# A change to a kernel

A Trainium2 kernel in raw Bass. Each change is traced through the code before it is run; then its result is given, and at the end why.

## The inputs

From the reference program:

~~~python
kernel_name = 'mk_gnn_resnorm_d1_gnn_r8_849a8b'
_drawn_inputs = setup_inputs
def setup_inputs(seed: int=0):
    np.random.seed(seed)
    _w = jnp.asarray
    def _rec_inputs():
        import jax
        import jax.numpy as jnp
        _gk = jax.random.key(seed)
        x = -0.0005121 + 1.001 * jax.random.normal(jax.random.fold_in(_gk, 1), (12500, 32), jnp.float32)
        src = jax.random.randint(jax.random.fold_in(_gk, 2), (400000,), 0, 12500, jnp.int32)
        dst = jax.random.randint(jax.random.fold_in(_gk, 3), (400000,), 0, 12500, jnp.int32)
        _o = jnp.argsort(dst, stable=True)
        src = src[_o]
        dst = dst[_o]
        edge_attr_32 = -9.77346e-05 + 0.999888 * jax.random.normal(jax.random.fold_in(_gk, 12), (400000, 32), jnp.float32)
        return (x, src, dst, edge_attr_32)
    x, src, dst, edge_attr_32 = _rec_inputs()
    def _L0_gnn_setup():
        import jax, jax.numpy as jnp
        import numpy as np
        N_NODES = 12500
        N_EDGES = 200000
        D = 32
        key = jax.random.key(seed)
        k1, k2, k3, k4, k5 = jax.random.split(key, 5)
        node_inputs = jax.random.normal(k1, (N_NODES, D), dtype=jnp.float32)
        edge_inputs = jax.random.normal(k2, (N_EDGES, D), dtype=jnp.float32)
        src = jax.random.randint(k3, (N_EDGES,), 0, N_NODES, dtype=jnp.int32)
        dst = jax.random.randint(k4, (N_EDGES,), 0, N_NODES, dtype=jnp.int32)
        lim = 1.0 / np.sqrt(D)
        W = jax.random.uniform(k5, (D, D), minval=-lim, maxval=lim, dtype=jnp.float32)
        b = jnp.zeros((D,), dtype=jnp.float32)
        eps = jnp.zeros((1,), dtype=jnp.float32)
        return {'node_inputs': node_inputs, 'edge_inputs': edge_inputs, 'src': src, 'dst': dst, 'W': W, 'b': b, 'eps': eps}
    _L0_gnn_all = _L0_gnn_setup()
    _L0_gnn_in = {k: v for k, v in _L0_gnn_all.items() if k in ('W', 'b', 'eps')}
    del _L0_gnn_all
    return {'x': x, 'src': src, 'dst': dst, 'edge_attr_32': edge_attr_32, 'L0_gnn_W': _L0_gnn_in['W'], 'L0_gnn_b': _L0_gnn_in['b'], 'L0_gnn_eps': _L0_gnn_in['eps']}
def setup_inputs(seed=0):
    import zlib
    import numpy as np
    out = dict(_drawn_inputs(seed))
    spreads = {'L0_gnn_b': (0.0, 0.708)}
    factors = {}
    for name, (base, spread) in spreads.items():
        noise = np.random.default_rng([zlib.crc32(name.encode()), seed]).standard_normal(out[name].shape)
        drawn = base * np.exp(spread * noise) if base else spread * noise
        out[name] = jnp.asarray(drawn.astype(out[name].dtype))
    for name, factor in factors.items():
        out[name] = (out[name] * factor).astype(out[name].dtype)
    return out
~~~

## The kernel

This version passes the check below. Lines that stand in the diff are not repeated here, as marked.

~~~python
# ... lines 1 to 9 stand in the diff
    TILES = 25
# ... lines 11 to 117 stand in the diff
        far_gathered = sem("far_gathered")
        far_sums = sem("far_sums")
        far_msgs = sem("far_msgs")
        far_step = sem("far_step")
        far_onehot = sem("far_onehot")
        far_win = sem("far_win")
# ... lines 124 to 158 stand in the diff
            with sp.If(reach >= WINDOW):
                with sp.Fori(0, BATCHES) as b:
                    sp.wait_ge(far_added, b * WINDOWS + 1)
                    sp.dma_start(index[0][:, :], one(src_v, b)).then_inc(far_loaded, 16)
                    sp.dma_start(msg[0][:, :], one(edge_v, b)).then_inc(far_loaded, 16)
            for g in range(OGROUPS):
                t = slice(g * OGROUP, (g + 1) * OGROUP)
                sp.wait_ge(out_ready, g + 1)
                sp.dma_start(out_v[:, t, :], y_sb[:, t, :]).then_inc(out_stored, 16)
            sp.wait_ge(out_stored, 16 * OGROUPS)
        @block.gpsimd
# ... lines 170 to 234 stand in the diff
                    iota[:, 0:WINDOW].rearrange("p (o w) -> p o w", o=1).to_broadcast([P, TILES, WINDOW]),
                    which.to_broadcast([P, TILES, WINDOW]), ALU.is_equal)
# ... lines 237 to 259 stand in the diff
            reach = dve.value_load(span_max[0:1, 0:1], min_val=0, max_val=NODES)
            dve.wait_ge(win_added, BATCHES)
            with dve.If(reach >= WINDOW):
                nc.vector.memset(far[:, :], 0.0).then_inc(far_added, 1)
                with dve.Fori(0, BATCHES) as b:
                    relb = rel[:, bass.ds(b, 1), :].rearrange("p o j -> p (o j)")
                    dve.wait_ge(far_gathered, b * (16 * TILES) + 16 * TILES)
                    dve.wait_ge(far_loaded, b * 32 + 32)
                    nc.vector.tensor_tensor(msg[0][:, :], rows[0][:, :], msg[0][:, :], ALU.add).then_inc(far_sums, 1)
                    nc.vector.tensor_scalar(far[:, :], relb, base_all[:, bass.ds(b, 1)], 1.0, ALU.add, ALU.add).then_inc(far_step, 1)
                    dve.wait_ge(far_step, b * (WINDOWS + 3) + 1)
                    nc.vector.scalar_tensor_tensor(far[:, :], relb, float(WINDOW), far[:, :], ALU.is_ge, ALU.mult).then_inc(far_step, 1)
                    dve.wait_ge(far_step, b * (WINDOWS + 3) + 2)
                    nc.vector.tensor_scalar(far[:, :], far[:, :], 1.0, None, ALU.subtract).then_inc(far_step, 1)
                    with dve.Fori(0, WINDOWS) as w:
                        dve.wait_ge(far_step, b * (WINDOWS + 3) + w + 3)
                        mark(0, far[:, :].rearrange("p (j o) -> p j o", o=1)).then_inc(far_onehot, 1)
# ... lines 277 to 284 stand in the diff
                t = slice(g * OGROUP, (g + 1) * OGROUP)
# ... lines 286 to 312 stand in the diff
                with act.Fori(0, BATCHES) as b:
                    act.wait_ge(far_sums, b + 1)
                    nc.scalar.activation(msg[0][:, :], msg[0][:, :], ACT.Relu).then_inc(far_msgs, 1)
            for g in range(OGROUPS):
                t = slice(g * OGROUP, (g + 1) * OGROUP)
                act.wait_ge(z_ready, g + 1)
                if g >= 2:
                    act.wait_ge(var_ready, g - 1)
                nc.scalar.activation(sq[g % 2][:, :, :], z_group(g), ACT.Square).then_inc(sq_ready, 1)
                act.wait_ge(var_ready, g + 1)
                nc.scalar.activation(rstd[:, t], var[:, t], ACT.Sqrt, bias=lneps[:, 0:1], scale=1.0 / D).then_inc(std_ready, 1)
# ... lines 324 to 331 stand in the diff
                    pe.wait_ge(x_copied, g - 1)
                for t in range(TGROUP):
                    last = nc.tensor.transpose(xT[g % 2][0:D, t * NP:(t + 1) * NP], x_sb[:, g * TGROUP + t, :],
                                               ident[0:NP, 0:NP])
# ... lines 336 to 350 stand in the diff
            with pe.If(reach >= WINDOW):
                with pe.Fori(0, BATCHES) as b:
                    with pe.Fori(0, WINDOWS) as w:
                        pe.wait_ge(far_msgs, b + 1)
# ... lines 355 to 375 stand in the diff
    out = nc.dram_tensor("out", list(x.shape), mb.dt.float32, kind="ExternalOutput").ap()
    gnn_kernel(nc, *args, out)
    r = run_bass_kernel_spmd(nc, [arrays], core_ids=[0])
    return r.results[0]["out"]
~~~

## The check

Each version is built for the chip and then run in the instruction-level simulator with its race detector on. The run must end, and the outputs must be finite and agree with the reference within bounds. A version can fail by a data race, a semaphore race, a deadlock, NaN or inf, wrong values, a read of memory that it has not written, or a refusal by the build. The simulator fills memory that was never written with NaN and refuses most reads of bytes that still belong to an earlier tile.

## Change 1, to the kernel above

~~~diff
--- before.py
+++ after.py
@@ -1,9 +1,13 @@
 import concourse.bass as bass
 from concourse import mybir
+from collections import namedtuple
 from contextlib import ExitStack
+Step = namedtuple("Step", "b slot use first pairs halves pair pair_slot pair_use")
 P = 128
-def gnn_kernel(nc, x, src, dst, edge, weight, bias, eps, out):
-    F32, I32 = mybir.dt.float32, mybir.dt.int32
+PARTS = 3
+FEATURES = 6
+def gnn_kernel(nc, x, src, dst, edge, weight, bias, eps, node_of, near_table, out):
+    F32, I32, BF16 = mybir.dt.float32, mybir.dt.int32, mybir.dt.bfloat16
     ALU, ACT, AX = mybir.AluOpType, mybir.ActivationFunctionType, mybir.AxisListType
     NODES, D = x.shape
     EDGES = src.shape[0]
@@ -11,107 +15,161 @@
     BATCH = P * TILES
     BATCHES = EDGES // BATCH
     RING = 4
-    PEEL = RING + (BATCHES - RING) % RING
-    ROUNDS = (BATCHES - PEEL) // RING
-    WINDOW = 192
+    PEEL, LAST = RING + 1, RING
+    ROUNDS = (BATCHES - PEEL - LAST) // RING
+    ROW = TILES * D
+    LOOK = 2
+    POOLED = TILES - LOOK
+    HALF = P * LOOK
+    COLS = 2 * HALF
+    BLOCKS = -(-NODES // P)
+    FULL = NODES // P
+    HALF_BLOCKS = BLOCKS // 2
+    BY_ACT = 28
+    BY_DVE = HALF_BLOCKS - BY_ACT
+    ACT_RING, DVE_RING, NEAR_RING = 4, 3, 2
+    WINDOW = 128
     WINDOWS = -(-NODES // WINDOW)
-    ROW = TILES * D
+    PAD = (WINDOWS + 1) * WINDOW
+    GROUPS = 3
+    SUMS = GROUPS * D
     NP = 125
     NT = NODES // NP
     TGROUP = 4
     OGROUP = 10
     OGROUPS = NT // OGROUP
     LN_EPS = 1e-5
-    assert EDGES == BATCH * BATCHES and NODES == NP * NT and PEEL + ROUNDS * RING == BATCHES
-    assert NT % TGROUP == 0 and NT % OGROUP == 0 and BATCHES <= P
+    assert EDGES == BATCH * BATCHES and PEEL + ROUNDS * RING + LAST == BATCHES and BATCHES <= P
+    assert NODES == NP * NT and NT % TGROUP == 0 and NT % OGROUP == 0 and SUMS + D == P
+    assert BATCHES % 2 == 1 and BLOCKS == 2 * HALF_BLOCKS
+    assert BY_ACT % ACT_RING == 0 and BY_ACT % NEAR_RING == 0 and BY_DVE % DVE_RING == 0
+    by_act = [(i + 1) * BY_ACT // HALF_BLOCKS > i * BY_ACT // HALF_BLOCKS for i in range(HALF_BLOCKS)]
+    assert by_act[-1]
     src_v = src.rearrange("(b p j) -> b p j", p=P, j=TILES)
+    src_rows = src.rearrange("(b e) -> b e", e=BATCH)
     dst_v = dst.rearrange("(b p j) -> p b j", p=P, j=TILES)
     dst_rows = dst.rearrange("(b e) -> b e", e=BATCH)
     edge_v = edge.rearrange("(b p j) f -> b p (j f)", p=P, j=TILES)
     x_v = x.rearrange("(p t) f -> p t f", t=NT)
+    x_blocks = x[0:FULL * P, :].rearrange("(b p) f -> p b f", p=P)
     out_v = out.rearrange("(p t) f -> p t f", t=NT)
     base_dram = nc.dram_tensor("base_dram", [1, BATCHES], F32, kind="Internal").ap()
+    feat_dram = nc.dram_tensor("feat_dram", [BATCHES - 1, FEATURES, HALF], BF16, kind="Internal").ap()
     ctx = ExitStack()
     with ctx:
         def sb(name, shape, dt=F32):
             return ctx.enter_context(nc.sbuf_tensor(name, shape, dt))
-        def ps(name, shape):
-            return ctx.enter_context(nc.psum_tensor(name, shape, F32))
+        def ps(name):
+            return ctx.enter_context(nc.psum_tensor(name, [P, 512], F32))
         def sem(name):
             return ctx.enter_context(nc.semaphore(name))
         index = [sb(f"index{s}", [P, TILES], I32) for s in range(RING)]
         rows = [sb(f"rows{s}", [P, ROW]) for s in range(RING)]
         msg = [sb(f"msg{s}", [P, ROW]) for s in range(RING)]
         onehot = [sb(f"onehot{s}", [P, TILES, WINDOW]) for s in range(2)]
-        win = [ps(f"win{s}", [P, 512]) for s in range(2)]
-        PAD = (WINDOWS + 1) * WINDOW
-        hT = sb("hT", [2 * D + 1, PAD])
-        aggT = hT[0:D, :]
+        win = [ps(f"win{s}") for s in range(2)]
+        parts = sb("parts", [P, BLOCKS, PARTS, D], BF16)
+        near = sb("near", [P, BLOCKS + 1, P], BF16)
+        nodes = sb("nodes", [P, BLOCKS])
+        feat = [sb(f"feat{s}", [P, 2, HALF], BF16) for s in range(2)]
+        look_act = [sb(f"look_act{s}", [P, COLS], BF16) for s in range(ACT_RING)]
+        look_dve = [sb(f"look_dve{s}", [P, COLS], BF16) for s in range(DVE_RING)]
+        found_sb = sb("found_sb", [PARTS * D, COLS])
+        add_parts = sb("add_parts", [PARTS * D, D])
+        near_ps = [ps(f"near_ps{s}") for s in range(NEAR_RING)]
+        src_ps = ps("src_ps")
+        found_ps = ps("found_ps")
+        back_ps = ps("back_ps")
+        aggX = sb("aggX", [P, PAD])
         x_sb = sb("x_sb", [NP, NT, D])
         rel = sb("rel", [P, BATCHES, TILES])
+        dst_sb = rel[:, :, :].bitcast(I32)
         base_all = sb("base_all", [P, BATCHES])
         base_row = sb("base_row", [1, BATCHES], I32)
         span_row = sb("span_row", [1, BATCHES])
         span_max = sb("span_max", [1, 1], I32)
-        dst_sb = sb("dst_sb", [P, BATCHES, TILES], I32)
-        dst_b = sb("dst_b", [BATCHES, BATCH], I32)
+        wb = sb("wb", [P, D])
+        bias_row = sb("bias_row", [1, OGROUP, D])
+        ones_row = sb("ones_row", [1, NP])
+        x_stage = aggX[:, 0:BLOCKS * D].rearrange("p (b f) -> p b f", f=D)
+        dst_b = onehot[0][0:BATCHES, :, :].rearrange("p j w -> p (j w)").bitcast(I32)
+        src_b = onehot[1][0:BATCHES - 1, :, :].rearrange("p j w -> p (j w)").bitcast(I32)
         dmin = sb("dmin", [BATCHES, 1])
         dmax = sb("dmax", [BATCHES, 1])
         base_i = sb("base_i", [BATCHES, 1], I32)
         span = sb("span", [BATCHES, 1])
+        hi_i, lo_i, sq_i, q_i, r_i = (sb(f"{n}_i", [BATCHES - 1, HALF], I32) for n in ("hi", "lo", "dsq", "q", "r"))
+        hi_f, lo_f = (sb(f"{n}_f", [BATCHES - 1, HALF]) for n in ("hi", "lo"))
+        feat_all = sb("feat_all", [BATCHES - 1, FEATURES, HALF], BF16)
         iota_sb = sb("iota_sb", [P, WINDOW], I32)
         lane_i = sb("lane_i", [P, 1], I32)
         lane = sb("lane", [P, 1])
         ident = sb("ident", [P, P])
-        eps_sb = sb("eps_sb", [D, 1])
-        scale = sb("scale", [D, 1])
-        w_sb = sb("w_sb", [D, D])
-        wb = sb("wb", [2 * D + 1, D])
-        wmean = sb("wmean", [2 * D + 1, 1])
+        scale = sb("scale", [P, 1])
+        w_rep = sb("w_rep", [D, P])
+        w_mean = sb("w_mean", [P, 1])
+        ident_c = sb("ident_c", [P, D])
+        bias_mean = sb("bias_mean", [1, 1])
         far = sb("far", [P, TILES])
+        passes_done = sb("passes_done", [1, 1])
         lneps = sb("lneps", [NP, 1])
-        passes_done = sb("passes_done", [1, 1])
-        iota = ps("iota", [P, 512])
-        xT = [ps(f"xT{s}", [P, 512]) for s in range(2)]
-        z = [ps(f"z{s}", [P, 512]) for s in range(2)]
+        iota = ps("iota")
+        xT = near_ps
+        z = near_ps
+        y_sb = x_sb
         var = sb("var", [NP, NT])
         rstd = sb("rstd", [NP, NT])
-        y_sb = x_sb
-        sq = [sb(f"sq{s}", [NP, OGROUP, D]) for s in range(2)]
+        sq = [onehot[s][0:NP, 0:OGROUP, 0:D] for s in range(2)]
         index_loaded = [sem(f"index_loaded{s}") for s in range(RING)]
         edges_loaded = [sem(f"edges_loaded{s}") for s in range(RING)]
         rows_gathered = [sem(f"rows_gathered{s}") for s in range(RING)]
+        first_gathered = sem("first_gathered")
+        gathers_started = sem("gathers_started")
         sums_ready = sem("sums_ready")
+        sums_step = sem("sums_step")
         msgs_ready = sem("msgs_ready")
         onehot_ready = sem("onehot_ready")
         win_ready = sem("win_ready")
         win_added = sem("win_added")
+        feat_loaded = [sem(f"feat_loaded{s}") for s in range(2)]
+        src_ready = sem("src_ready")
+        near_ready = sem("near_ready")
+        look_act_ready = sem("look_act_ready")
+        look_act_used = sem("look_act_used")
+        look_dve_ready = sem("look_dve_ready")
+        look_dve_used = sem("look_dve_used")
+        found_copied = sem("found_copied")
+        back_ready = sem("back_ready")
         dst_loaded = sem("dst_loaded")
+        src_loaded = sem("src_loaded")
         x_loaded = sem("x_loaded")
+        stage_cleared = sem("stage_cleared")
+        stage_loaded = sem("stage_loaded")
+        tables_loaded = sem("tables_loaded")
+        weights_loaded = sem("weights_loaded")
         small_loaded = sem("small_loaded")
+        hi_parts = sem("hi_parts")
+        parts_ready = sem("parts_ready")
+        feat_ready = sem("feat_ready")
+        feat_written = sem("feat_written")
         bases_ready = sem("bases_ready")
         base_written = sem("base_written")
         base_rows_loaded = sem("base_rows_loaded")
         base_all_loaded = sem("base_all_loaded")
-        gathers_started = sem("gathers_started")
         iota_ready = sem("iota_ready")
         ident_ready = sem("ident_ready")
         setup_step = sem("setup_step")
-        wT_ready = sem("wT_ready")
+        w_ready = sem("w_ready")
         wb_ready = sem("wb_ready")
-        bias_loaded = sem("bias_loaded")
         xT_ready = sem("xT_ready")
-        scale_ready = sem("scale_ready")
-        rel_ready = sem("rel_ready")
+        x_copied = sem("x_copied")
         span_ready = sem("span_ready")
-        h_started = sem("h_started")
-        x_copied = sem("x_copied")
         agg_ready = sem("agg_ready")
         z_ready = sem("z_ready")
-        ln_step = sem("ln_step")
         sq_ready = sem("sq_ready")
         var_ready = sem("var_ready")
         std_ready = sem("std_ready")
+        rstd_ready = sem("rstd_ready")
         out_ready = sem("out_ready")
         out_stored = sem("out_stored")
         far_loaded = sem("far_loaded")
@@ -124,35 +182,55 @@
         far_added = sem("far_added")
         block = ctx.enter_context(nc.Block())
         def batches(eng, step):
+            def at(b, rounds):
+                ahead = (b + 1) // 2
+                halves = (0, 1) if b == 0 else ((b - 1) % 2,) if b < BATCHES - 2 else ()
+                step(Step(b=rounds * RING + b, slot=b % RING, use=rounds + b // RING, first=b < RING,
+                          pairs=rounds * (RING // 2) + (b + 1) // 2, halves=halves,
+                          pair=rounds * (RING // 2) + ahead, pair_slot=ahead % 2, pair_use=rounds + ahead // 2))
             for b in range(PEEL):
-                step(b, b % RING, b // RING)
+                at(b, 0)
             with eng.Fori(0, ROUNDS) as i:
                 for u in range(RING):
-                    step(i * RING + (PEEL + u), (PEEL + u) % RING, i + (PEEL + u) // RING)
-        h_v = hT[:, 0:NODES].rearrange("f (p t) -> f t p", t=NT)
+                    at(PEEL + u, i)
+            for b in range(BATCHES - LAST, BATCHES):
+                at(b, 0)
+        def wait_count(eng, semaphore, count):
+            if not (isinstance(count, int) and count <= 0):
+                eng.wait_ge(semaphore, count)
+        aggX_v = aggX[:, 0:NODES].rearrange("f (p t) -> f t p", t=NT)
         def xT_group(g):
             return xT[g % 2][0:D, 0:TGROUP * NP].rearrange("f (t p) -> f t p", p=NP)
         def z_group(g):
             return z[g % 2][0:NP, 0:OGROUP * D].rearrange("p (t f) -> p t f", f=D)
         def one(ap3, b):
             return ap3[bass.ds(b, 1), :, :].rearrange("o p f -> (o p) f")
+        def feat_of(pair):
+            return feat_dram[bass.ds(pair * 2, 2), :, :].rearrange("h r c -> r h c")
         @block.sync
         def _(sp):
             sp.dma_start(index[0][:, :], src_v[0]).then_inc(index_loaded[0], 16)
-            sp.dma_start(dst_b[:, :], dst_rows).then_inc(dst_loaded, 16)
-            sp.dma_start(x_sb[:, :, :], x_v).then_inc(x_loaded, 16)
-            sp.dma_start(w_sb[:, :], weight).then_inc(small_loaded, 16)
-            sp.dma_start(eps_sb[:, :], eps.rearrange("(a b) -> a b", a=1).to_broadcast([D, 1])).then_inc(small_loaded, 16)
-            sp.dma_start(wb[2 * D:2 * D + 1, :], bias.rearrange("(a f) -> a f", a=1)).then_inc(bias_loaded, 16)
-            def load(b, slot, use):
-                first = isinstance(use, int) and use == 0
-                if not first:
-                    sp.wait_ge(rows_gathered[slot], use * (16 * TILES))
-                if not (first and slot == 0):
-                    sp.dma_start(index[slot][:, :], one(src_v, b)).then_inc(index_loaded[slot], 16)
-                if not first:
-                    sp.wait_ge(win_ready, b - RING + 1)
-                sp.dma_start(msg[slot][:, :], one(edge_v, b)).then_inc(edges_loaded[slot], 16)
+            k = (BATCHES - 1) // 16 * 16
+            sp.dma_start(src_b[0:k, :], src_rows[1:1 + k, :]).then_inc(src_loaded, 16)
+            sp.dma_start(src_b[k:, :], src_rows[1 + k:, :]).then_inc(src_loaded, 16)
+            sp.wait_ge(stage_cleared, 1)
+            sp.dma_start(near[0:FEATURES, :, :], near_table.bitcast(BF16).rearrange("r (b p) -> r b p", p=P)).then_inc(tables_loaded, 16)
+            sp.dma_start(nodes[:, :], node_of).then_inc(tables_loaded, 16)
+            sp.dma_start(x_stage[:, 0:FULL, :], x_blocks).then_inc(stage_loaded, 16)
+            sp.dma_start(x_stage[0:NODES - FULL * P, FULL, :], x[FULL * P:NODES, :]).then_inc(stage_loaded, 16)
+            def load(s):
+                if not s.first:
+                    sp.wait_ge(rows_gathered[s.slot], s.use * (16 * POOLED))
+                if not (s.first and s.slot == 0):
+                    sp.dma_start(index[s.slot][:, :], one(src_v, s.b)).then_inc(index_loaded[s.slot], 16)
+                if not s.first:
+                    sp.wait_ge(win_ready, s.b - RING + 1)
+                sp.dma_start(msg[s.slot][:, :], one(edge_v, s.b)).then_inc(edges_loaded[s.slot], 16)
+                if s.halves == (0,):
+                    if s.first:
+                        sp.wait_ge(feat_written, 16)
+                    wait_count(sp, found_copied, s.pair - 1)
+                    sp.dma_start(feat[s.pair_slot][0:FEATURES, :, :], feat_of(s.pair)).then_inc(feat_loaded[s.pair_slot], 16)
             batches(sp, load)
             sp.wait_ge(span_ready, 1)
             reach = sp.value_load(span_max[0:1, 0:1], min_val=0, max_val=NODES)
@@ -170,65 +248,94 @@
         def _(pool):
             nc.gpsimd.iota(iota_sb[:, :], pattern=[[1, WINDOW]], base=0, channel_multiplier=0).then_inc(iota_ready, 1)
             nc.gpsimd.iota(lane_i[:, :], pattern=[[0, 1]], base=0, channel_multiplier=1).then_inc(iota_ready, 1)
-            def gather_tiles(slot, done):
-                pool.sem_inc(gathers_started, 1)
-                for j in range(TILES):
+            def gather_tiles(slot, tiles, done):
+                for j in tiles:
                     pool.indirect_dma_start(
                         rows[slot][:, j * D:(j + 1) * D], None, x,
                         bass.IndirectOffsetOnAxis(index[slot][:, j:j + 1], 0)).then_inc(done, 16)
-            def gather(b, slot, use):
-                if not (isinstance(use, int) and use == 0):
-                    pool.wait_ge(sums_ready, b - RING + 1)
-                pool.wait_ge(index_loaded[slot], use * 16 + 16)
-                gather_tiles(slot, rows_gathered[slot])
+            def gather(s):
+                if not s.first:
+                    pool.wait_ge(sums_ready, s.b - RING + 1)
+                pool.wait_ge(index_loaded[s.slot], s.use * 16 + 16)
+                pool.sem_inc(gathers_started, 1)
+                gather_tiles(s.slot, range(POOLED), rows_gathered[s.slot])
+                if s.first and s.slot == 0:
+                    gather_tiles(s.slot, range(POOLED, TILES), first_gathered)
             batches(pool, gather)
             pool.wait_ge(span_ready, 1)
             reach = pool.value_load(span_max[0:1, 0:1], min_val=0, max_val=NODES)
             with pool.If(reach >= WINDOW):
                 with pool.Fori(0, BATCHES) as b:
                     pool.wait_ge(far_loaded, b * 32 + 32)
-                    gather_tiles(0, far_gathered)
+                    pool.sem_inc(gathers_started, 1)
+                    gather_tiles(0, range(TILES), far_gathered)
         @block.vector
         def _(dve):
             steps = [0]
-            def wait_own(ins):
+            def own(ins):
                 steps[0] += 1
                 ins.then_inc(setup_step, 1)
                 dve.wait_ge(setup_step, steps[0])
+            nc.vector.memset(feat[0][:, :, :].bitcast(F32), 0.0)
+            nc.vector.memset(feat[1][:, :, :].bitcast(F32), 0.0)
+            nc.vector.memset(near[:, :, :].bitcast(F32), 0.0)
+            nc.vector.memset(x_stage[:, FULL, :], 0.0).then_inc(stage_cleared, 1)
             dve.wait_ge(dst_loaded, 16)
-            nc.vector.tensor_reduce(dmin[:, :], dst_b[:, :], AX.X, ALU.min)
-            wait_own(nc.vector.tensor_reduce(dmax[:, :], dst_b[:, :], AX.X, ALU.max))
+            nc.vector.tensor_reduce(dmin[:, :], dst_b, AX.X, ALU.min)
+            own(nc.vector.tensor_reduce(dmax[:, :], dst_b, AX.X, ALU.max))
             nc.vector.tensor_copy(base_i[:, :], dmin[:, :])
             nc.vector.tensor_tensor(span[:, :], dmax[:, :], dmin[:, :], ALU.subtract).then_inc(bases_ready, 1)
+            dve.wait_ge(src_loaded, 32)
+            looked = src_b.rearrange("b (p j) -> b p j", j=TILES)[:, :, POOLED:TILES]
+            def split(v):
+                return v[:, :].rearrange("b (p j) -> b p j", j=LOOK)
+            nc.vector.tensor_scalar(split(hi_i), looked, 7, None, ALU.logical_shift_right)
+            own(nc.vector.tensor_scalar(split(lo_i), looked, P - 1, None, ALU.bitwise_and))
+            nc.vector.tensor_copy(hi_f[:, :], hi_i[:, :])
+            nc.vector.tensor_copy(lo_f[:, :], lo_i[:, :])
+            nc.vector.tensor_copy(feat_all[:, 0, :], hi_i[:, :])
+            own(nc.vector.tensor_copy(feat_all[:, 1, :], lo_i[:, :]))
+            nc.vector.tensor_tensor(hi_f[:, :], hi_f[:, :], hi_f[:, :], ALU.mult)
+            own(nc.vector.tensor_tensor(lo_f[:, :], lo_f[:, :], lo_f[:, :], ALU.mult))
+            own(nc.vector.tensor_tensor(sq_i[:, :], hi_f[:, :], lo_f[:, :], ALU.add))
+            nc.vector.tensor_scalar(q_i[:, :], sq_i[:, :], 7, None, ALU.logical_shift_right)
+            own(nc.vector.tensor_scalar(r_i[:, :], sq_i[:, :], P - 1, None, ALU.bitwise_and))
+            nc.vector.tensor_copy(feat_all[:, 2, :], q_i[:, :])
+            nc.vector.tensor_copy(feat_all[:, 3, :], r_i[:, :])
+            nc.vector.memset(feat_all[:, 4:6, :], 1.0).then_inc(feat_ready, 1)
             dve.wait_ge(iota_ready, 2)
-            wait_own(nc.vector.tensor_copy(lane[:, :], lane_i[:, :]))
+            own(nc.vector.tensor_copy(lane[:, :], lane_i[:, :]))
             nc.vector.tensor_copy(iota[:, 0:WINDOW], iota_sb[:, :])
             nc.vector.tensor_scalar(ident[:, :], iota_sb[:, 0:P], lane[:, 0:1], None, ALU.is_equal).then_inc(ident_ready, 1)
+            dve.wait_ge(ident_ready, 1)
+            own(nc.vector.tensor_tensor(add_parts[:, :], ident[0:PARTS * D, 0:D], ident[0:PARTS * D, D:2 * D], ALU.add))
+            own(nc.vector.tensor_tensor(add_parts[:, :], add_parts[:, :], ident[0:PARTS * D, 2 * D:3 * D], ALU.add))
+            dve.wait_ge(stage_loaded, 32)
+            for n in range(PARTS):
+                own(nc.vector.tensor_copy(parts[:, :, n, :], x_stage))
+                if n < PARTS - 1:
+                    own(nc.vector.tensor_tensor(x_stage, x_stage, parts[:, :, n, :], ALU.subtract))
+            nc.vector.memset(aggX[0:SUMS, :], 0.0).then_inc(parts_ready, 1)
             nc.vector.memset(lneps[:, :], LN_EPS)
-            nc.vector.memset(hT[2 * D:2 * D + 1, :], 1.0)
-            wait_own(nc.vector.memset(hT[0:D, NODES:PAD], 0.0))
+            nc.vector.memset(ones_row[:, :], 1.0)
             dve.wait_ge(base_all_loaded, 32)
-            nc.vector.tensor_tensor(rel[:, :, :], dst_sb[:, :, :],
-                                    base_all[:, :].rearrange("p (b o) -> p b o", o=1).to_broadcast([P, BATCHES, TILES]),
-                                    ALU.subtract).then_inc(rel_ready, 1)
+            own(nc.vector.tensor_tensor(rel[:, :, :], dst_sb,
+                                        base_all[:, :].rearrange("p (b o) -> p b o", o=1).to_broadcast([P, BATCHES, TILES]),
+                                        ALU.subtract))
             dve.wait_ge(base_rows_loaded, 32)
             nc.vector.tensor_reduce(span_max[0:1, 0:1], span_row[0:1, :], AX.X, ALU.max).then_inc(span_ready, 1)
             dve.wait_ge(small_loaded, 32)
-            wait_own(nc.vector.tensor_scalar(scale[:, :], eps_sb[:, :], 1.0, None, ALU.add))
-            dve.wait_ge(x_copied, NT // TGROUP)
-            nc.vector.tensor_scalar(aggT[:, 0:NODES], hT[D:2 * D, 0:NODES], scale[:, 0:1], None, ALU.mult).then_inc(h_started, 1)
-            dve.wait_ge(wT_ready, 1)
-            dve.wait_ge(bias_loaded, 16)
-            nc.vector.tensor_reduce(wmean[0:D, :], z[0][0:D, 0:D], AX.X, ALU.add)
-            wait_own(nc.vector.tensor_reduce(wmean[2 * D:2 * D + 1, :], wb[2 * D:2 * D + 1, :], AX.X, ALU.add))
-            nc.vector.tensor_scalar(wmean[0:D, :], wmean[0:D, :], 1.0 / D, None, ALU.mult)
-            wait_own(nc.vector.tensor_scalar(wmean[2 * D:2 * D + 1, :], wmean[2 * D:2 * D + 1, :], 1.0 / D, None, ALU.mult))
-            nc.vector.tensor_scalar(wb[0:D, :], z[0][0:D, 0:D], wmean[0:D, 0:1], None, ALU.subtract)
-            nc.vector.tensor_scalar(wb[D:2 * D, :], ident[D:2 * D, D:2 * D], 1.0 / D, None, ALU.subtract)
-            nc.vector.tensor_scalar(wb[2 * D:2 * D + 1, :], wb[2 * D:2 * D + 1, :], wmean[2 * D:2 * D + 1, 0:1], None,
-                                    ALU.subtract).then_inc(wb_ready, 1)
-            dve.wait_ge(h_started, 1)
-            dve.wait_ge(rel_ready, 1)
+            nc.vector.tensor_scalar(scale[:, :], scale[:, :], 1.0, None, ALU.add)
+            nc.vector.tensor_scalar(ident_c[SUMS:P, :], ident[SUMS:P, SUMS:P], 1.0 / D, None, ALU.subtract)
+            own(nc.vector.tensor_reduce(bias_mean[:, :], bias_row[:, 0, :], AX.X, ALU.add))
+            own(nc.vector.tensor_scalar(bias_mean[:, :], bias_mean[:, :], 1.0 / D, None, ALU.mult))
+            nc.vector.tensor_scalar(bias_row[:, :, :], bias_row[:, :, :], bias_mean[:, 0:1], None, ALU.subtract)
+            dve.wait_ge(w_ready, 1)
+            own(nc.vector.tensor_reduce(w_mean[:, :], back_ps[:, 0:D], AX.X, ALU.add))
+            own(nc.vector.tensor_scalar(w_mean[:, :], w_mean[:, :], 1.0 / D, None, ALU.mult))
+            own(nc.vector.tensor_scalar(wb[:, :], back_ps[:, 0:D], w_mean[:, 0:1], None, ALU.subtract))
+            nc.vector.scalar_tensor_tensor(wb[SUMS:P, :], wb[SUMS:P, :], scale[SUMS:P, 0:1], ident_c[SUMS:P, :],
+                                           ALU.mult, ALU.add).then_inc(wb_ready, 1)
             def mark(slot2, which):
                 return nc.vector.tensor_tensor(
                     onehot[slot2][:, :, :],
@@ -237,23 +344,46 @@
             def add_window(b, slot2):
                 base = dve.value_load(base_row[0:1, bass.ds(b, 1)], min_val=0, max_val=NODES - 1)
                 dve.wait_ge(win_ready, b + 1)
-                if not (isinstance(b, int) and b == 0):
-                    dve.wait_ge(win_added, b)
-                at = aggT[0:D, bass.ds(base, WINDOW)]
-                nc.vector.tensor_tensor(at, at, win[slot2][0:D, 0:WINDOW], ALU.add).then_inc(win_added, 1)
-            def batch(b, slot, use):
-                first = isinstance(use, int) and use == 0
-                slot2 = slot % 2
-                if not (first and slot < 2):
-                    dve.wait_ge(win_ready, b - 1)
-                which = rel[:, bass.ds(b, 1), :].rearrange("p o j -> p (o j)").rearrange("p (j o) -> p j o", o=1)
+                wait_count(dve, win_added, b)
+                at = aggX[0:SUMS, bass.ds(base, WINDOW)]
+                nc.vector.tensor_tensor(at, at, win[slot2][0:SUMS, 0:WINDOW], ALU.add).then_inc(win_added, 1)
+            def sum_edges(s):
+                slot2 = s.slot % 2
+                if not (s.first and s.slot < 2):
+                    dve.wait_ge(win_ready, s.b - 1)
+                which = rel[:, bass.ds(s.b, 1), :].rearrange("p o j -> p (o j)").rearrange("p (j o) -> p j o", o=1)
                 mark(slot2, which).then_inc(onehot_ready, 1)
-                dve.wait_ge(rows_gathered[slot], use * (16 * TILES) + 16 * TILES)
-                dve.wait_ge(edges_loaded[slot], use * 16 + 16)
-                nc.vector.tensor_tensor(msg[slot][:, :], rows[slot][:, :], msg[slot][:, :], ALU.add).then_inc(sums_ready, 1)
-                if not (first and slot == 0):
-                    add_window(b - 1, (slot - 1) % 2)
-            dve.wait_ge(base_rows_loaded, 32)
+                dve.wait_ge(rows_gathered[s.slot], s.use * (16 * POOLED) + 16 * POOLED)
+                dve.wait_ge(edges_loaded[s.slot], s.use * 16 + 16)
+                to, of = msg[s.slot], rows[s.slot]
+                if s.first and s.slot == 0:
+                    dve.wait_ge(first_gathered, 16 * LOOK)
+                    nc.vector.tensor_tensor(to[:, :], of[:, :], to[:, :], ALU.add).then_inc(sums_ready, 1)
+                else:
+                    got, looked_up = slice(0, POOLED * D), slice(POOLED * D, ROW)
+                    nc.vector.tensor_tensor(to[:, got], of[:, got], to[:, got], ALU.add).then_inc(sums_step, 1)
+                    dve.wait_ge(back_ready, s.pairs)
+                    dve.wait_ge(sums_step, s.b)
+                    half = (s.slot + 1) % 2
+                    nc.vector.tensor_tensor(to[:, looked_up], back_ps[:, half * LOOK * D:(half + 1) * LOOK * D],
+                                            to[:, looked_up], ALU.add).then_inc(sums_ready, 1)
+                    add_window(s.b - 1, (s.slot - 1) % 2)
+            def look_up(s, half):
+                n = s.pair * (2 * BY_DVE) + half * BY_DVE
+                dve.wait_ge(src_ready, s.pair + 1)
+                for i, bl in enumerate(half * HALF_BLOCKS + i for i in range(HALF_BLOCKS) if not by_act[i]):
+                    wait_count(dve, look_dve_used, n + (i + 1 - DVE_RING))
+                    nc.vector.tensor_scalar(look_dve[i % DVE_RING][:, :], src_ps[:, :], nodes[:, bl:bl + 1], None,
+                                            ALU.is_equal).then_inc(look_dve_ready, 1)
+            def batch(s):
+                start = s.first and s.slot == 0
+                if start:
+                    sum_edges(s)
+                    dve.wait_ge(tables_loaded, 32)
+                for half in s.halves:
+                    look_up(s, half)
+                if not start:
+                    sum_edges(s)
             batches(dve, batch)
             add_window(BATCHES - 1, (BATCHES - 1) % 2)
             dve.wait_ge(span_ready, 1)
@@ -277,8 +407,8 @@
                         dve.wait_ge(far_onehot, b * WINDOWS + w + 1)
                         nc.vector.tensor_scalar(far[:, :], far[:, :], float(WINDOW), None, ALU.subtract).then_inc(far_step, 1)
                         dve.wait_ge(far_win, b * WINDOWS + w + 1)
-                        at = aggT[0:D, bass.ds(w * WINDOW, WINDOW)]
-                        nc.vector.tensor_tensor(at, at, win[0][0:D, 0:WINDOW], ALU.add).then_inc(far_added, 1)
+                        at = aggX[0:SUMS, bass.ds(w * WINDOW, WINDOW)]
+                        nc.vector.tensor_tensor(at, at, win[0][0:SUMS, 0:WINDOW], ALU.add).then_inc(far_added, 1)
                 dve.wait_ge(far_added, BATCHES * WINDOWS + 1)
             nc.vector.memset(passes_done[:, :], 0.0).then_inc(agg_ready, 1)
             for g in range(OGROUPS):
@@ -286,27 +416,56 @@
                 dve.wait_ge(sq_ready, g + 1)
                 nc.vector.tensor_reduce(var[:, t], sq[g % 2][:, :, :], AX.X, ALU.add).then_inc(var_ready, 1)
                 dve.wait_ge(std_ready, g + 1)
-                nc.vector.reciprocal(rstd[:, t], rstd[:, t]).then_inc(ln_step, 1)
-                dve.wait_ge(ln_step, g + 1)
+                nc.vector.reciprocal(rstd[:, t], rstd[:, t]).then_inc(rstd_ready, 1)
+                dve.wait_ge(rstd_ready, g + 1)
                 nc.vector.tensor_tensor(y_sb[:, t, :], z_group(g),
                                         rstd[:, t].rearrange("p (t o) -> p t o", o=1).to_broadcast([NP, OGROUP, D]),
                                         ALU.mult).then_inc(out_ready, 1)
         @block.scalar
         def _(act):
-            act.dma_start(dst_sb[:, :, :], dst_v).then_inc(base_all_loaded, 16)
+            act.dma_start(dst_b, dst_rows).then_inc(dst_loaded, 16)
+            act.dma_start(dst_sb, dst_v).then_inc(base_all_loaded, 16)
+            for r in range(P // D):
+                act.dma_start(w_rep[:, r * D:(r + 1) * D], weight).then_inc(weights_loaded, 16)
+            act.dma_start(scale[:, :], eps.rearrange("(a b) -> a b", a=1).to_broadcast([P, 1])).then_inc(small_loaded, 16)
+            act.dma_start(bias_row[:, :, :], bias.rearrange("(a o f) -> a o f", a=1, o=1).to_broadcast([1, OGROUP, D])).then_inc(small_loaded, 16)
+            act.dma_start(x_sb[:, :, :], x_v).then_inc(x_loaded, 16)
             act.wait_ge(bases_ready, 1)
             act.dma_start(base_dram.rearrange("o b -> b o"), dmin[:, :]).then_inc(base_written, 16)
             act.dma_start(base_row[0:1, :], base_i[:, :]).then_inc(base_rows_loaded, 16)
             act.dma_start(span_row[0:1, :], span[:, :]).then_inc(base_rows_loaded, 16)
+            act.wait_ge(feat_ready, 1)
+            act.dma_start(feat_dram, feat_all[:, :, :]).then_inc(feat_written, 16)
             act.wait_ge(base_written, 16)
             act.dma_start(base_all[:, :], base_dram.to_broadcast([P, BATCHES])).then_inc(base_all_loaded, 16)
+            act.wait_ge(feat_written, 16)
+            act.dma_start(feat[0][0:FEATURES, :, :], feat_of(0)).then_inc(feat_loaded[0], 16)
+            act.wait_ge(parts_ready, 1)
             for g in range(NT // TGROUP):
                 act.wait_ge(xT_ready, g + 1)
-                nc.scalar.copy(h_v[D:2 * D, g * TGROUP:(g + 1) * TGROUP, :], xT_group(g)).then_inc(x_copied, 1)
-            def relu(b, slot, use):
-                act.wait_ge(sums_ready, b + 1)
-                nc.scalar.activation(msg[slot][:, :], msg[slot][:, :], ACT.Relu).then_inc(msgs_ready, 1)
-            batches(act, relu)
+                nc.scalar.copy(aggX_v[SUMS:P, g * TGROUP:(g + 1) * TGROUP, :], xT_group(g)).then_inc(x_copied, 1)
+            def relu(s):
+                act.wait_ge(sums_ready, s.b + 1)
+                nc.scalar.activation(msg[s.slot][:, :], msg[s.slot][:, :], ACT.Relu).then_inc(msgs_ready, 1)
+            def look_up(s, half):
+                n = s.pair * (2 * BY_ACT) + half * BY_ACT
+                for i in range(BY_ACT):
+                    act.wait_ge(near_ready, n + (i + 1))
+                    wait_count(act, look_act_used, n + (i + 1 - ACT_RING))
+                    nc.scalar.activation(look_act[i % ACT_RING][:, :], near_ps[i % NEAR_RING][:, :], ACT.Relu).then_inc(look_act_ready, 1)
+                if half == 1:
+                    act.wait_ge(look_act_used, n + BY_ACT)
+                    wait_count(act, back_ready, s.pair)
+                    nc.scalar.copy(found_sb[:, :], found_ps[0:PARTS * D, :]).then_inc(found_copied, 1)
+            def batch(s):
+                start = s.first and s.slot == 0
+                if start:
+                    relu(s)
+                for half in s.halves:
+                    look_up(s, half)
+                if not start:
+                    relu(s)
+            batches(act, batch)
             act.wait_ge(span_ready, 1)
             reach = act.value_load(span_max[0:1, 0:1], min_val=0, max_val=NODES)
             with act.If(reach >= WINDOW):
@@ -324,8 +483,8 @@
         @block.tensor
         def _(pe):
             pe.wait_ge(ident_ready, 1)
-            pe.wait_ge(small_loaded, 32)
-            nc.tensor.transpose(z[0][0:D, 0:D], w_sb[:, :], ident[0:D, 0:D]).then_inc(wT_ready, 1)
+            pe.wait_ge(weights_loaded, 16 * (P // D))
+            nc.tensor.matmul(back_ps[:, 0:D], w_rep[:, :], ident[0:D, 0:D], start=True, stop=True).then_inc(w_ready, 1)
             pe.wait_ge(x_loaded, 16)
             for g in range(NT // TGROUP):
                 if g >= 2:
@@ -336,15 +495,72 @@
                 last.then_inc(xT_ready, 1)
             def sum_tiles(slot, slot2):
                 for j in range(TILES):
-                    last = nc.tensor.matmul(win[slot2][0:D, 0:WINDOW], msg[slot][:, j * D:(j + 1) * D],
-                                            onehot[slot2][:, j, :], start=(j == 0), stop=(j == TILES - 1))
+                    g = j % GROUPS
+                    last = nc.tensor.matmul(win[slot2][g * D:(g + 1) * D, 0:WINDOW], msg[slot][:, j * D:(j + 1) * D],
+                                            onehot[slot2][:, j, :], start=(j < GROUPS), stop=(j >= TILES - GROUPS))
                 return last
-            def batch(b, slot, use):
-                if not (isinstance(use, int) and use == 0 and slot < 2):
-                    pe.wait_ge(win_added, b - 1)
-                pe.wait_ge(onehot_ready, b + 1)
-                pe.wait_ge(msgs_ready, b + 1)
-                sum_tiles(slot, slot % 2).then_inc(win_ready, 1)
+            def sum_batch(s):
+                if not (s.first and s.slot < 2):
+                    pe.wait_ge(win_added, s.b - 1)
+                pe.wait_ge(onehot_ready, s.b + 1)
+                pe.wait_ge(msgs_ready, s.b + 1)
+                sum_tiles(s.slot, s.slot % 2).then_inc(win_ready, 1)
+            def look_up(s, half):
+                edges = feat[s.pair_slot][:, :, :].rearrange("r h c -> r (h c)")
+                n_act = s.pair * (2 * BY_ACT) + half * BY_ACT
+                n_dve = s.pair * (2 * BY_DVE) + half * BY_DVE
+                mine = [half * HALF_BLOCKS + i for i in range(HALF_BLOCKS) if by_act[i]]
+                def distance(a):
+                    wait_count(pe, look_act_ready, n_act + (a + 1 - NEAR_RING))
+                    nc.tensor.matmul(near_ps[a % NEAR_RING][:, :], near[:, mine[a], :], edges, start=True, stop=True).then_inc(near_ready, 1)
+                if half == 0:
+                    pe.wait_ge(feat_loaded[s.pair_slot], s.pair_use * 16 + 16)
+                    wait_count(pe, look_dve_ready, n_dve)
+                    nc.tensor.matmul(src_ps[:, :], near[:, BLOCKS, :], edges, start=True, stop=True).then_inc(src_ready, 1)
+                for a in range(NEAR_RING):
+                    distance(a)
+                if half == 0:
+                    wait_count(pe, found_copied, s.pair)
+                a = d = 0
+                for i in range(HALF_BLOCKS):
+                    bl = half * HALF_BLOCKS + i
+                    if by_act[i]:
+                        pe.wait_ge(look_act_ready, n_act + (a + 1))
+                        hot, used = look_act[a % ACT_RING], look_act_used
+                    else:
+                        pe.wait_ge(look_dve_ready, n_dve + (d + 1))
+                        hot, used = look_dve[d % DVE_RING], look_dve_used
+                    nc.tensor.matmul(found_ps[0:PARTS * D, :], parts[:, bl, :, :].rearrange("p n f -> p (n f)"), hot[:, :],
+                                     start=(bl == 0), stop=(bl == BLOCKS - 1)).then_inc(used, 1)
+                    if by_act[i]:
+                        if a + NEAR_RING < BY_ACT:
+                            distance(a + NEAR_RING)
+                        a += 1
+                    else:
+                        d += 1
+            def turn_back(s):
+                pe.wait_ge(found_copied, s.pair + 1)
+                pe.wait_ge(sums_ready, s.b + 1)
+                found_v = found_sb[:, :].rearrange("r (h p j) -> r h j p", h=2, j=LOOK)
+                for h in range(2):
+                    for j in range(LOOK):
+                        at = (h * LOOK + j) * D
+                        last = nc.tensor.matmul(back_ps[:, at:at + D], found_v[:, h, j, :], add_parts[:, :], start=True, stop=True)
+                last.then_inc(back_ready, 1)
+            def batch(s):
+                start = s.first and s.slot == 0
+                if start:
+                    sum_batch(s)
+                    pe.wait_ge(tables_loaded, 32)
+                    pe.wait_ge(parts_ready, 1)
+                    pe.wait_ge(x_copied, NT // TGROUP)
+                    pe.wait_ge(wb_ready, 1)
+                for half in s.halves:
+                    look_up(s, half)
+                if not start:
+                    sum_batch(s)
+                if 1 in s.halves:
+                    turn_back(s)
             batches(pe, batch)
             pe.wait_ge(span_ready, 1)
             reach = pe.value_load(span_max[0:1, 0:1], min_val=0, max_val=NODES)
@@ -355,21 +571,36 @@
                         pe.wait_ge(far_added, b * WINDOWS + w + 1)
                         pe.wait_ge(far_onehot, b * WINDOWS + w + 1)
                         sum_tiles(0, 0).then_inc(far_win, 1)
-            pe.wait_ge(wb_ready, 1)
-            pe.wait_ge(x_copied, NT // TGROUP)
             pe.wait_ge(agg_ready, 1)
             for g in range(OGROUPS):
                 if g >= 2:
                     pe.wait_ge(out_ready, g - 1)
+                nc.tensor.matmul(z[g % 2][0:NP, 0:OGROUP * D], ones_row[:, :], bias_row[:, :, :].rearrange("p o f -> p (o f)"),
+                                 start=True, stop=False)
                 for t in range(OGROUP):
-                    last = nc.tensor.matmul(z[g % 2][0:NP, t * D:(t + 1) * D], h_v[:, g * OGROUP + t, :], wb[:, :], start=True, stop=True)
+                    last = nc.tensor.matmul(z[g % 2][0:NP, t * D:(t + 1) * D], aggX_v[:, g * OGROUP + t, :], wb[:, :],
+                                            start=False, stop=(t == OGROUP - 1))
                 last.then_inc(z_ready, 1)
+def tables(n_nodes):
+    import numpy as np
+    blocks = -(-n_nodes // P)
+    b, p = np.meshgrid(np.arange(blocks), np.arange(P), indexing="ij")
+    c = b * b + p * p
+    full = np.ones_like(b)
+    near = np.stack([2 * b, 2 * p, -P * full, -full, -P * (c // P), 1 - c % P])
+    last = np.zeros((FEATURES, 1, P), near.dtype)
+    last[0], last[1] = P, 1
+    near = np.concatenate([near, last], axis=1).astype(np.float32).reshape(FEATURES, -1)
+    bits = (np.ascontiguousarray(near).view(np.uint32) >> 16).astype(np.uint16)
+    return np.ascontiguousarray((P * b + p).T.astype(np.float32)), bits
 def kernel(x, src, dst, edge_attr_32, L0_gnn_W, L0_gnn_b, L0_gnn_eps):
     import numpy as np
     import concourse.bacc as bacc
     from concourse import mybir as mb
     from concourse.bass_utils import run_bass_kernel_spmd
-    given = {"x": x, "src": src, "dst": dst, "edge": edge_attr_32, "weight": L0_gnn_W, "bias": L0_gnn_b, "eps": L0_gnn_eps}
+    node_of, near_table = tables(x.shape[0])
+    given = {"x": x, "src": src, "dst": dst, "edge": edge_attr_32, "weight": L0_gnn_W, "bias": L0_gnn_b, "eps": L0_gnn_eps,
+             "node_of": node_of, "near_table": near_table}
     arrays = {f"in_{n}": np.ascontiguousarray(a) for n, a in given.items()}
     nc = bacc.Bacc("TRN2", target_bir_lowering=False, num_devices=1)
     args = [nc.dram_tensor(n, a.shape, mb.dt.from_np(a.dtype), kind="ExternalInput").ap() for n, a in arrays.items()]
~~~

### Trace

1. Hunks in order.
   - Constants: RING 4, PEEL 5, LAST 4, POOLED 23, LOOK 2, WINDOW 128, three column groups.
   - Buffers: `parts`, `near`, `nodes`, `feat`, look rings, `found_sb`, `aggX`. `x_stage` aliases `aggX`; `dst_b`/`src_b` and `sq` alias `onehot`; `dst_sb` aliases `rel`; `xT` and `z` alias `near_ps`.
   - `batches` now yields a `Step`.
   - sync: loads for tables, stage and `feat`.
   - gpsimd: 23 gathers per batch, plus 2 for batch 0 on `first_gathered`.
   - vector: feature build, parts split, folded weights, look-up, split sum.
   - scalar: more DMAs, Relu look-up, `found_ps` copy.
   - tensor: distance, look-up and turn-back matmuls; `win` in three groups; bias by matmul.
   - Host: `tables`.

2. Constants. BATCHES=400000/3200=125 and ROUNDS=(125-9)/4=29, so 5+116+4=125. BLOCKS=98, FULL=97 (12416 rows, 84 left), HALF_BLOCKS=49, BY_ACT=28, BY_DVE=21. 28 divides by 4 and 2, and 21 by 3. PAD=99*128=12672, and the highest window ends at 12499+128=12627. All asserts hold.

3. `Step` by hand.
   - b=0: halves (0,1), pair 0. b=1: half 0 of pair 1. b=2: half 1 of pair 1. b=3,4: pair 2.
   - Loop trip i, b=5: true batch 4i+5, slot 1, use i+1, pair 2i+3, pair_slot 1, pair_use i+1=(2i+3)//2. Correct.
   - Tail: b=121 and 122 do pair 61; 123 and 124 have none.
   - `feat_dram` has 124 rows, so pair 61 reads rows 122 and 123. In bounds.

4. Space. PSUM: win 2, near_ps 2, src, found, back, iota make 8 banks.
   SBUF per partition, main terms: index, rows, msg 26000; onehot 25600; parts 18816; near 25344; nodes 392; feat 2048; look rings 7168; found_sb 2048; add_parts 128; aggX 50688; x_sb 12800; rel 12500; the feature scratch 5120+2048+3072; small ones about 6000. The sum is about 199800 bytes. The Trainium skill's SBUF page gives about 208 KiB (212992) usable, so over 12 KB remains.

5. Are the features exact in bf16? The dot product is 2bh+2pl-128q-r-128(c//128)+1-c%128 = 1-(b-h)²-(p-l)². Relu gives 1 on a match and 0 otherwise. Largest factors are 194, 254 (even), 127, and q or c//128 up to 199; all fit eight significant bits. Block 98 of `near` gives 128*hi+lo, and `nodes[p,b]`=128b+p. Rows 6 to 127 of both operands are zeroed: `memset(near...)` precedes `stage_cleared`, which SP awaits before its table DMA. The `feat` memsets precede `feat_ready`, which precedes `feat_written` and both first `feat` DMAs.

6. Vector setup. `hi_i` and `lo_i` are followed by `own`; the copies end in `own`; the squares, `sq_i`, and q/r likewise. In each group the last instruction carries the waited increment. The parts loop uses `own` at each step, and the third part completes about 24 bits. Partitions 84 to 127 of block 97 keep the zero from the memset, so no unwritten read. `aggX[0:SUMS]` is then zeroed, and rows 96 to 127 are filled by ACT only after `act.wait_ge(parts_ready, 1)`. `aggX` therefore has no stage data left in columns read later.

7. Startup cycle? ACT waits bases_ready, feat_ready, feat_written, parts_ready. DVE before parts_ready waits dst_loaded (issued by ACT first), src_loaded, iota and stage_loaded (SP). Later DVE waits base_all_loaded 32, issued by ACT before its parts_ready wait, and w_ready, which PE raises before its transposes. No cycle.

8. Weights. `back_ps[m,n]`=W[n,m%32], and its mean over n is removed. Rows 96 on become scale*Wc+(I-1/D) by `scalar_tensor_tensor`. The aggregate groups each use Wc. That equals centred (scale*x+agg)W^T+x. `scale` and `ident_c` are written before later `own` waits. Bias enters first with `start=True` over 320 columns; the ten others have `start=False`, so they add, since the bits of those columns are set.

9. Is index[0] overwritten while batch 0's two extra gathers still read it? SP at b=4 waits `rows_gathered[0]` >= 368, which does not count `first_gathered`. But at b=3 (pair 2) SP has already waited `found_copied` >= 1. ACT raises that only after `relu` of batch 0, hence after `sums_ready` 1, which DVE issues after `dve.wait_ge(first_gathered, 16 * LOOK)`. The chain orders it; closed.

10. `feat` reuse. Pair 2 goes to feat[0] after found_copied 1, and that implies all 56 distance matmuls of pair 0. `feat_loaded[0]` is 16 from ACT, then 32, with PE's first wait already past. Middle: pair 2i+3 waits 2i+2, the copy of pair 2i+1. Correct.

11. Distance ring. At half 1 of pair 0, n_act=28: distance(0) waits look_act_ready 27, the last reader of near_ps[0] (a=26). distance(1) waits 28. ACT's ring waits used >= n+i-3. DVE's waits used >= n+i-2 for three slots. `src_ps` is rewritten after look_dve_ready >= 42*pair, which covers both halves.

12. `found_ps`. ACT copies after look_act_used >= n+28. Is the last matmul one of those? by_act[48]: 28>27, and `assert by_act[-1]`, so yes. The next `start=(bl == 0)` follows found_copied >= pair. `found_sb` is rewritten after back_ready >= pair, the previous turn-back.

13. `back_ps`. Turn-back at b=2 waits sums_ready 3, so batches 1 and 2 have read it. Batch 3 waits back_ready 2. Half (slot+1)%2 gives 0 for odd batches, and feat row 2*pair is batch 2*pair+1. Column h*256+2p+j matches `split`. The sum of columns `got` is awaited through sums_step (1 at b=1), before sums_ready is raised.

14. Main-loop cycle? PE at b does look-up, then waits msgs b+1; ACT does look-up, then relu; DVE look-up, then sum, which needs turn-back from an earlier PE batch. add_window(b-1) needs sum_batch(b-1), already before. PE needs win_added b-1, raised in DVE's batch b-1. SP at b=7 needs found_copied 3, from ACT batch 4, whose inputs are loaded. No cycle.

15. `win` groups: out partitions 0, 32, 64, starts at j=0,1,2, stops at 22,23,24. The Trainium skill's PSUM page makes the cleared bits per bank and 32-partition quadrant, so the three starts do not clear each other. Different column tiles may share a bank. The tile position follows the output's start partition; how the builder fills it is not printed.

16. Aliases at the end. `z` over near_ps: PE has awaited all look_act_ready. `sq` over `onehot`: ACT writes after z_ready, behind PE's last window matmul. `dst_sb` in place of `rel`: same size and address, element by element, after base_all_loaded 32. `src_b` is read before the first `mark` on onehot[1], same engine with waits between.

17. Spans: 3200 sorted edges at 32 per node cover about 100 nodes, with spread near 2, below 128; a larger span would take the far branch.

18. Weighing. No fault was found. The riskiest new access is the reload of index[0] at b=4, closed by `wait_count(sp, found_copied, s.pair - 1)` at b=3. Left over are builder acceptance of column-tiled fp32 matmuls and of the bitcast views. The forecast is a pass.

Verdict before the run: it passes the check (chance of passing: 86 in 100).

### Result

The version passed the check.

## Why change 1 passed

A near version was refused by the build:

~~~text
AssertionError: ran out of SBUF while allocating tensor rstd (dt.float32[125, 100]); need 400B, have 368B (base=228976, top=229344)
  line 603, in kernel: gnn_kernel(nc, *args, out)
  line 121, in gnn_kernel: rstd = sb("rstd", [NP, NT])
  line 61, in sb: return ctx.enter_context(nc.sbuf_tensor(name, shape, dt))
~~~

From that version to this one (the hunks that bear on the fault; 6 others are left out):

~~~diff
--- before.py
+++ after.py
@@ -83,6 +83,6 @@
         aggX = sb("aggX", [P, PAD])
         x_sb = sb("x_sb", [NP, NT, D])
-        dst_sb = sb("dst_sb", [P, BATCHES, TILES], I32)
         rel = sb("rel", [P, BATCHES, TILES])
+        dst_sb = rel[:, :, :].bitcast(I32)
         base_all = sb("base_all", [P, BATCHES])
         base_row = sb("base_row", [1, BATCHES], I32)
@@ -120,5 +120,5 @@
         var = sb("var", [NP, NT])
         rstd = sb("rstd", [NP, NT])
-        sq = [sb(f"sq{s}", [NP, OGROUP, D]) for s in range(2)]
+        sq = [onehot[s][0:NP, 0:OGROUP, 0:D] for s in range(2)]
         index_loaded = [sem(f"index_loaded{s}") for s in range(RING)]
         edges_loaded = [sem(f"edges_loaded{s}") for s in range(RING)]
@@ -315,5 +320,5 @@
             nc.vector.memset(ones_row[:, :], 1.0)
             dve.wait_ge(base_all_loaded, 32)
-            own(nc.vector.tensor_tensor(rel[:, :, :], dst_sb[:, :, :],
+            own(nc.vector.tensor_tensor(rel[:, :, :], dst_sb,
                                         base_all[:, :].rearrange("p (b o) -> p b o", o=1).to_broadcast([P, BATCHES, TILES]),
                                         ALU.subtract))
@@ -420,5 +425,5 @@
         def _(act):
             act.dma_start(dst_b, dst_rows).then_inc(dst_loaded, 16)
-            act.dma_start(dst_sb[:, :, :], dst_v).then_inc(base_all_loaded, 16)
+            act.dma_start(dst_sb, dst_v).then_inc(base_all_loaded, 16)
             for r in range(P // D):
                 act.dma_start(w_rep[:, r * D:(r + 1) * D], weight).then_inc(weights_loaded, 16)
~~~

The resource that ran out in the near version is SBUF. `rel` and the `dst` table each need 125 × 25 × 4 = 12500 bytes per partition. The passing code stores them once: `dst_sb = rel[:, :, :].bitcast(I32)`.

The near version allocated `dst_sb` separately. It stopped at `rstd`: 400B needed, 368B left, a shortfall of 32B. Removing the separate table moves that base from 228976 to about 216476. The two `sq` tensors, 1280 bytes each, came after `rstd` and would also not have fitted; they now lie in `onehot`. Giving `near` and `feat` P partitions rather than FEATURES adds no bytes per partition, because the allocator reserves a tensor's bytes on all 128.

The deciding rule, a hard allocator limit, comes from the message. Its top, 229344, agrees with the roughly 208 KiB usable that the skill's SBUF page gives if allocation starts after the 16 KiB scratch.

Sharing is sound. `dve.wait_ge(base_all_loaded, 32)` covers both the `dst` load and `base_all`. One `tensor_tensor` then replaces each integer with its difference at the same address, and `own` waits for it. No later line reads `dst_sb`. `sq` is written only after `z_ready`, behind the last window matmul.

The trace in hindsight. The forecast was right. Step 4 decided the space question: its terms recount to 199792 bytes, against about 212,800, leaving about 13,000. The near version's extra 12500 and 2560 bring that to 214852, over the limit, in line with a refusal. The message comes earlier, at `rstd`, where the same sum gives 211892 against the allocator's 212592 (228976 less 16384), so the real layout holds about 700 bytes more than the sum. Step 16 closed the aliases that pay for the room. Steps 9 to 13 recount correctly: 368 for the gathers, 27 for the distance ring, 42 per pair, `found_copied` 1 at b=3, `sums_ready` 3 at b=2. Step 15 left the builder's tile positions open and step 18 the bitcast views; the pass settles both for the build and simulator, not for the chip (not run).

To carry over. When a change adds large SBUF tables, sum bytes per partition for every tensor regardless of its partition count, then check that each alias which saves space has its last old read ordered before or within the write that replaces it.
